# A change to a kernel

A Trainium2 kernel in Tile. Each change is traced through the code before it is run; then its result is given, and at the end why.

## The inputs

From the reference program:

~~~python
kernel_name = 'mk_adaln_d2_jaxref_r8_7e34f6'
~~~

The reference program's inputs, by name, type and shape:

~~~text
L0_attn_x: float32 [8, 256, 128]
L0_attn_W_qkv: float32 [128, 384]
L0_attn_b_qkv: float32 [384]
L0_attn_W_out: float32 [128, 128]
L0_attn_b_out: float32 [128]
L0_ffn_Wfc_s: float32 [128, 512]
L0_ffn_bfc_s: float32 [512]
L0_ffn_Wproj_s: float32 [512, 128]
L0_ffn_bproj_s: float32 [128]
L0_ffn_Wr: float32 [128, 8]
L0_ffn_Wfc: float32 [8, 128, 512]
L0_ffn_bfc: float32 [8, 512]
L0_ffn_Wproj: float32 [8, 512, 128]
L0_ffn_bproj: float32 [8, 128]
L0_c: float32 [8, 128]
L0_wmod: float32 [128, 768]
L1_attn_w_q: float32 [16, 64, 128]
L1_attn_w_k: float32 [16, 64, 128]
L1_attn_w_v: float32 [16, 64, 128]
L1_attn_w_o: float32 [128, 1024]
L1_ffn_gate_w: float32 [128, 16]
L1_ffn_gate_b: float32 [16]
L1_ffn_shared_wg: float32 [128, 64]
L1_ffn_shared_wu: float32 [128, 64]
L1_ffn_shared_wd: float32 [64, 128]
L1_ffn_experts_wg: float32 [16, 128, 64]
L1_ffn_experts_wu: float32 [16, 128, 64]
L1_ffn_experts_wd: float32 [16, 64, 128]
L1_c: float32 [8, 128]
L1_wmod: float32 [128, 768]
~~~

## The kernel

This version passes the check below. Parts that the changes do not touch are left out, as marked.

~~~python
import math
from contextlib import ExitStack
import concourse.bass as bass
import concourse.tile as tile
from concourse import mybir
from concourse.masks import make_causal_mask, make_identity
from concourse._compat import with_exitstack
F32 = mybir.dt.float32
BF16 = mybir.dt.bfloat16
I32 = mybir.dt.int32
AF = mybir.ActivationFunctionType
ALU = mybir.AluOpType
AX = mybir.AxisListType
P = 128
B, S = 8, 256
NT = B * S
TW = 512
NW = NT // TW
NTT = NT // P
# ... lines 20 to 22 left out
E0, FC = 8, 4
E1, I1 = 16, 64
EPS = 1e-5
# ... lines 26 to 33 left out
def general_path(ctx: ExitStack, tc: tile.TileContext, i: dict, out: bass.AP):
    nc = tc.nc
    const = ctx.enter_context(tc.tile_pool(name="const", bufs=1))
    w1p = ctx.enter_context(tc.tile_pool(name="w1", bufs=1))
    xp = ctx.enter_context(tc.tile_pool(name="x", bufs=1))
    lnp = ctx.enter_context(tc.tile_pool(name="ln", bufs=2))
    small = ctx.enter_context(tc.tile_pool(name="small", bufs=4))
    ps = ctx.enter_context(tc.tile_pool(name="ps", bufs=1, space=bass.MemoryType.PSUM))
    def ps_a(shape, name):
        return ps.tile(shape, F32, tag="a", bufs=3, name=name)
    def ps_b(shape, name):
        return ps.tile(shape, F32, tag="b", bufs=2, name=name)
    def ps_c(shape, name):
        return ps.tile(shape, F32, tag="c", bufs=1, name=name)
    def ps_d(shape, name):
        return ps.tile(shape, F32, tag="d", bufs=2, name=name)
# ... lines 50 to 69 left out
    w0p = l0.enter_context(tc.tile_pool(name="w0", bufs=1))
# ... lines 71 to 73 left out
    wout = load(w0p, "wout", nc.gpsimd)
# ... lines 75 to 81 left out
    eps = const.tile([P, 1], F32, name="eps")
# ... lines 83 to 106 left out
    def modulation(n):
        sc = small.tile([P, B], F32, tag="sc", name=f"sc{n}")
        nc.scalar.activation(sc, cT[n], AF.Silu)
        mp = ps_c([P, 6, B], f"mp{n}")
        for k in range(6):
            nc.tensor.matmul(out=mp[:, k, :], lhsT=wmod[n][:, bass.ts(k, P)], rhs=sc, start=True, stop=True)
        md = const.tile([P, 6, B], F32, tag=f"md{n}", name=f"md{n}")
        nc.vector.tensor_copy(md, mp)
        for k in (1, 4):
            nc.vector.tensor_scalar_add(md[:, k, :], md[:, k, :], 1.0)
        for k in (2, 5):
            neg = small.tile([P, B], F32, tag="neg", name=f"neg{n}{k}")
            sign = small.tile([P, B], F32, tag="sign", name=f"sign{n}{k}")
            g = md[:, k, :]
            nc.vector.tensor_scalar(neg, g, -1.0, None, ALU.mult)
            nc.vector.tensor_scalar(sign, g, 0.0, 2.0, ALU.is_ge, ALU.mult)
            nc.vector.tensor_tensor(neg, neg, g, ALU.max)
            nc.vector.tensor_scalar(neg, neg, 0.25, None, ALU.max)
            nc.vector.scalar_tensor_tensor(g, sign, -1.0, neg, ALU.add, ALU.mult)
        return md
    md = [modulation(n) for n in range(2)]
    def layernorm(w, m, ks, kc, tag):
        nt = TW // P
# ... lines 130 to 133 left out
        mv = small.tile([P, nt, 2], F32, tag="mv", name=f"mv{tag}")
# ... lines 135 to 137 left out
        rstd = small.tile([P, nt, 1], F32, tag="rstd", name=f"rstd{tag}")
# ... lines 139 to 154 left out
    def attention(pool, dh, project, scores, finish, layer):
# ... lines 156 to 175 left out
        def stage_transpose(b, g, part):
# ... lines 177 to 181 left out
            pt = pool.tile([P, 4, P], F32, tag="pt", bufs=3, name=f"pt{tag}")
            evacuate(pt, tp)
            state["pt", b, g, part] = pt
        def stage_values(b, g, part):
            pt = state.pop(("pt", b, g, part))
# ... lines 187 to 234 left out
    def top2_weights(pool, p, ne, tag):
        shape = [P, NTT, ne]
        rk = rank[:, E1 - ne :].unsqueeze(1).to_broadcast(shape)
        work = pool.tile(shape, F32, tag="tw", name=f"tw{tag}")
        eq = pool.tile(shape, F32, tag="teq", name=f"teq{tag}")
        sel = pool.tile(shape, F32, tag="tsel", name=f"tsel{tag}")
        best = [pool.tile([P, NTT, 1], F32, tag=f"tb{k}", name=f"tb{k}{tag}") for k in range(2)]
# ... lines 242 to 258 left out
    def router_logits(wr, ne, tag):
        lg = ps_c([P, NTT, ne], f"lg{tag}")
# ... lines 261 to 264 left out
    def gate_rows(pool, gates, tag):
        nt, ne = gates.shape[1], gates.shape[2]
# ... lines 267 to 274 left out
    with tc.tile_pool(name="at0", bufs=2) as ap0:
# ... lines 276 to 304 left out
        def finish0(b, osb):
# ... lines 306 to 308 left out
            aT = ap0.tile([P, S], F32, tag="aT", name=f"aT0_{b}")
# ... lines 310 to 314 left out
            xb = batch_cols(x, b)
# ... lines 316 to 321 left out
    with tc.tile_pool(name="ff0", bufs=2) as fp0, tc.tile_pool(name="rt0", bufs=1) as rp0:
        lg = router_logits(l0_wr, E0, "0")
        shape = [P, NTT, E0]
        pr = rp0.tile(shape, F32, name="pr0")
        red = rp0.tile([P, NTT, 1], F32, name="red0")
# ... lines 327 to 332 left out
        gates0 = top2_weights(rp0, pr, E0, "0")
# ... lines 334 to 346 left out
        def ffn0_project(w, e, hs, gb):
# ... lines 348 to 357 left out
            if e == E0:
                for j in range(TW // S):
                    b = w * (TW // S) + j
                    xb = batch_cols(x, b)
# ... lines 362 to 374 left out
    with tc.tile_pool(name="at1", bufs=2) as ap1:
# ... lines 376 to 416 left out
        def finish1(b, osb):
            aT = ap1.tile([P, NC1, S], F32, tag="aT", name=f"aT1_{b}")
# ... lines 419 to 428 left out
            xb = batch_cols(x, b)
# ... lines 430 to 433 left out
    with tc.tile_pool(name="ff1", bufs=3) as fp1, tc.tile_pool(name="rt1", bufs=1) as rp1:
        lg = router_logits(w1["gate_w"], E1, "1")
        pr = rp1.tile([P, NTT, E1], F32, name="pr1")
# ... lines 437 to 439 left out
        NP = E1 // 2
# ... lines 441 to 455 left out
        def ffn1_project(w, p, a):
# ... lines 457 to 460 left out
            if p == NP:
                t = fp1.tile([P, TW], F32, tag="t", name=f"tf1_{w}")
                nc.vector.tensor_tensor(t, h[w], outs[w], ALU.add)
                for j in range(TW // S):
                    b = w * (TW // S) + j
                    xb = batch_cols(x, b)
# ... lines 467 to 469 left out
                ot = ps_b([P, TW // P, P], f"ot_{w}")
# ... lines 471 to 482 left out
def fast_path(ctx: ExitStack, tc: tile.TileContext, i: dict, out: bass.AP, bad: bass.AP):
    nc = tc.nc
    const = ctx.enter_context(tc.tile_pool(name="const", bufs=1))
    w1p = ctx.enter_context(tc.tile_pool(name="w1", bufs=1))
    xp = ctx.enter_context(tc.tile_pool(name="x", bufs=1))
    lnp = ctx.enter_context(tc.tile_pool(name="ln", bufs=2))
    small = ctx.enter_context(tc.tile_pool(name="small", bufs=4))
# ... lines 490 to 493 left out
    w0p = l0.enter_context(tc.tile_pool(name="w0", bufs=1))
    ap0 = l0.enter_context(tc.tile_pool(name="at0", bufs=2))
    pp_scope = ExitStack()
    pp = pp_scope.enter_context(tc.tile_pool(name="ps0", bufs=2, space=bass.MemoryType.PSUM))
    def ps_ln(shape, name):
        return pp.tile(shape, F32, tag="p", name=name)
# ... lines 500 to 503 left out
    TT = TW // P
# ... lines 505 to 516 left out
    wout = load(w0p, "wout", nc.sync)
# ... lines 518 to 521 left out
    g12 = xp.tile([P, NTT, 2], F32, name="g12")
# ... lines 523 to 525 left out
    eps = const.tile([P, 1], F32, name="eps")
# ... lines 527 to 530 left out
    allb = const.tile([P, P], BF16, name="allb")
# ... lines 532 to 549 left out
    before = const.tile([P, P], BF16, name="before")
# ... lines 551 to 573 left out
    GB, GA, SB, CB, BG, SA, CA = range(7)
# ... lines 575 to 579 left out
    def modulation(n):
        mp = ps_ln([P, 7, B], f"mp{n}")
        for k, what in enumerate((SA, CA, GA, SB, CB, GB)):
            nc.tensor.matmul(
                out=mp[:, what, :], lhsT=wmod[n][:, bass.ts(k, P)], rhs=silu_c[n], start=True, stop=True
            )
        m = md[n]
        nc.vector.tensor_copy(m[:, SA:, :], mp[:, SA:, :])
        nc.vector.tensor_scalar_add(m[:, CA, :], m[:, CA, :], 1.0)
        nc.vector.tensor_copy(m[:, 0:BG, :], mp[:, 0:BG, :])
    def finish_modulation(n):
        m = md[n]
        nc.vector.tensor_scalar_add(m[:, CB, :], m[:, CB, :], 1.0)
        for k in (GA, GB):
            neg = small.tile([P, B], F32, tag="neg", name=f"neg{n}{k}")
            sign = small.tile([P, B], F32, tag="sign", name=f"sign{n}{k}")
            g = m[:, k, :]
            nc.vector.tensor_scalar(neg, g, -1.0, None, ALU.mult)
            nc.vector.tensor_scalar(sign, g, 0.0, 2.0, ALU.is_ge, ALU.mult)
            nc.vector.tensor_tensor(neg, neg, g, ALU.max)
            nc.vector.tensor_scalar(neg, neg, 0.25, None, ALU.max)
            nc.vector.scalar_tensor_tensor(g, sign, -1.0, neg, ALU.add, ALU.mult)
        nc.vector.tensor_scalar(m[:, BG, :], m[:, GA, :], bout, None, ALU.mult)
    def rows_of(n, m):
        rp = ps_ln([7 * B, P], f"mr{n}")
        nc.tensor.transpose(rp, m.rearrange("p k b -> p (k b)"), ident)
        rows = small.tile([7 * B, P], F32, tag="mrows", bufs=2, name=f"mrows{n}")
        nc.vector.tensor_copy(rows, rp)
        rd = dram.tile([7, B, P], F32, name=f"mrd{n}")
        nc.sync.dma_start(out=rd.rearrange("k b p -> (k b) p"), in_=rows)
        return rd
    def spread(t, rd, first, n):
        nc.sync.dma_start(
            out=t.rearrange("p k b c -> p (k b c)"),
            in_=rd[first : first + n].rearrange("k b c -> (k b c)").partition_broadcast(P),
        )
    mdb0 = w0p.tile([P, 4, B, P], F32, name="mdb0")
    def layernorm_steps(w, m, ks, kc, tag, ps_, tokens=None):
        measure, normalise, modulate = layernorm_parts(w, m, ks, kc, tag, ps_, tokens)
# ... lines 619 to 622 left out
    def layernorm_parts(w, m, ks, kc, tag, ps_, tokens=None, tiles=range(TT)):
        kept = []
        nt = len(tiles)
        by_power = tag.startswith(('0', '1a0'))
        def measure():
            st = small.tile([P, nt, 6], F32, tag="st", name=f"st{tag}")
            mv = small.tile([P, nt, 2], F32, tag="mv", name=f"mv{tag}")
            for k, j in enumerate(tiles):
                nc.vector.bn_stats(st[:, k, :], x[w][:, j, :])
            for k in range(nt):
# ... lines 633 to 639 stand in the diff
            rstd, mv = kept.pop(), kept.pop()
            if not by_power:
                nc.scalar.activation(rstd, mv[:, :, 1:2], AF.Sqrt, bias=eps)
                nc.vector.reciprocal(rstd, rstd)
            xn = lnp.tile([P, nt, P], F32, tag="xn", name=f"xn{tag}")
            for k, j in enumerate(tiles):
                nc.vector.tensor_scalar(
                    xn[:, k, :], x[w][:, j, :], mv[:, k, 0:1], rstd[:, k, :], ALU.subtract, ALU.mult
                )
            kept.append(xn)
        def modulate():
# ... lines 651 to 660 left out
            if tokens:
                tokens(w, xn)
        return [measure, normalise, modulate]
    def of_batches(rows, w):
        return rows[:, bass.ts(w, 2), :].unsqueeze(2).to_broadcast([P, 2, 2, P])
# ... lines 666 to 670 left out
    def batch_cols(tiles, b):
        return tiles[b * S // TW][:, bass.ds(b * S % TW, S)]
    def batch_tokens(b):
        return x[b // 2][:, bass.ts(b % 2, 2), :]
    def judge(r):
        g = good[:, 0 : r.shape[1]]
        nc.vector.scalar_tensor_tensor(g, r, R_MIN, g, ALU.is_ge, ALU.mult)
        nc.vector.scalar_tensor_tensor(g, r, R_MAX, g, ALU.is_le, ALU.mult)
    def causal(pt):
        nc.gpsimd.affine_select(
            out=pt, in_=pt, compare_op=ALU.is_ge, fill=0.0, base=0,
            pattern=[[0, pt.shape[1]], [1, P]], channel_multiplier=-1,
        )
# ... lines 684 to 686 left out
                scores(*units[n])
                also(n)
            if n >= lag:
                values(*units[n - lag])
# ... lines 691 to 697 stand in the diff
        work = pool.tile(shape, F32, tag="tw", name=f"tw{tag}")
        eq = pool.tile(shape, F32, tag="teq", name=f"teq{tag}")
        top = pool.tile([P, shape[1], 1], F32, tag="ttop", name=f"ttop{tag}")
        for k in range(2):
            src = p if k == 0 else work
            nc.vector.tensor_reduce(best[:, :, k : k + 1], src, AX.X, ALU.max)
            nc.vector.tensor_tensor(eq, src, best[:, :, k : k + 1].to_broadcast(shape), ALU.is_equal)
            nc.vector.tensor_tensor(eq, eq, rk, ALU.mult)
# ... lines 706 to 712 stand in the diff
            self.pool, self.tag, self.ne, self.nt, self.nd = pool, tag, ne, nt, nd
            self.cap = cap = nt * P
            self.placed = 0
            f32 = lambda shape, name: pool.tile(shape, F32, name=f"{name}{tag}")
            self.s12 = f32([P, nt, 2, ne], "s12")
            self.slot = f32([P, nt, 2], "slot")
            self.region = f32([P, ne], "region")
            self.seen = pool.tile([P, nt + 1, ne], BF16, name=f"seen{tag}")
            self.yidx = pool.tile([P, nt, 2], I32, name=f"yidx{tag}")
            self.rowi = pool.tile([P, nd], I32, name=f"rowi{tag}")
            self.widx = pool.tile([P, nd], I32, name=f"widx{tag}")
            self.xs = dram.tile([ne * cap, P], F32, name=f"xs{tag}")
            self.ys = dram.tile([(ne + nd) * P, P], F32, name=f"ys{tag}")
            nc.gpsimd.tensor_scalar(self.region, num[:, :ne], float(cap), 0.0, ALU.mult, ALU.add)
            nc.gpsimd.memset(self.seen[:, 0, :], 0.0)
        def tmp(self, shape, name, dt=F32, bufs=2):
            return self.pool.tile(shape, dt, tag=name, bufs=bufs, name=f"{name}{self.tag}_{self.n}")
        def clear(self, zero):
            m = zero.shape[1]
            self.fill = nc.sync.dma_start(
                out=self.xs.rearrange("(p a) c -> p (a c)", p=P).rearrange("p (n m) -> p n m", m=m),
                in_=zero.unsqueeze(1).to_broadcast([P, self.ne * self.cap // m, m]),
            ).ins
            self.scatters = []
        def place(self, *args):
            for _ in self.place_steps(*args):
                pass
        def place_steps(self, first, nt, tokens, ps_):
            n = self.n = self.placed
            self.placed += 1
            ne = self.ne
            shape = [P, nt, ne]
# ... lines 745 to 757 stand in the diff
            nc.vector.tensor_tensor(pick, s, at.unsqueeze(2).to_broadcast([P, nt, 2, ne]), ALU.mult)
            slot = self.slot[:, bass.ds(first, nt)]
            nc.vector.tensor_reduce(slot, pick, AX.X, ALU.add)
            idx = self.tmp([P, nt, 2], "idx", I32)
# ... lines 762 to 772 stand in the diff
            if len(self.scatters) + 1 < 2 * self.nt:
                if self.scatters:
                    tc.declare_no_dep(ins, group=group, reason="different rows")
                    tc.add_manual_dep(ins, self.fill.name, WAIT, reason="rows are cleared first")
# ... lines 777 to 781 left out
        def tables(self, *args):
            for _ in self.tables_steps(*args):
                pass
        def tables_steps(self, ps_, rows):
            ne, nd, cap = self.ne, self.nd, self.cap
            self.n = "t"
            once = lambda shape, name: self.tmp(shape, name, bufs=1)
            cnt = ps_([P, ne], f"cnt{self.tag}")
            nc.tensor.matmul(out=cnt, lhsT=allb, rhs=self.seen[:, self.nt, :], start=True, stop=True)
# ... lines 791 to 793 left out
            more = once([P, ne, nm], "more")
            nc.vector.tensor_tensor(
                more, cnt.unsqueeze(2).to_broadcast([P, ne, nm]), steps.unsqueeze(1).to_broadcast([P, ne, nm]),
                ALU.is_gt,
            )
            nmore = once([P, ne, 1], "nmore")
            nc.vector.tensor_reduce(nmore, more, AX.X, ALU.add)
            first = once([P, ne, 1], "first")
# ... lines 802 to 812 left out
            on_ = once([P, nd, ne], "on_")
            nc.vector.tensor_tensor(
                on_, tiles.unsqueeze(2).to_broadcast([P, nd, ne]), first_r.to_broadcast([P, nd, ne]), ALU.is_ge
            )
            expert = once([P, nd, 1], "expert")
            nc.vector.tensor_reduce(expert, on_, AX.X, ALU.add)
            nc.vector.tensor_tensor(on_, on_, begin.to_broadcast([P, nd, ne]), ALU.mult)
            row = once([P, nd, 1], "row")
            nc.vector.tensor_reduce(row, on_, AX.X, ALU.max)
# ... lines 822 to 825 left out
            nc.vector.tensor_scalar(self.rowi, rown, float(P), float(ne * cap - P), ALU.add, ALU.min)
            wnum = -float(P)
            if rows:
# ... lines 829 to 833 left out
            yield
            nt = self.s12.shape[1]
            shape = [P, nt, 2, ne]
            picks = once(shape, "picks")
            q = once([P, nt, 2], "q")
            s12, slot = self.s12, self.slot
            nc.vector.tensor_tensor(
# ... lines 841 to 846 stand in the diff
            nc.vector.tensor_scalar(jump, jump, float((ne - 1) * P), None, ALU.add)
# ... lines 848 to 853 stand in the diff
            nc.vector.tensor_tensor(far, far, jumps, ALU.mult)
            nc.vector.tensor_tensor(slot, slot, far, ALU.add)
            nc.vector.scalar_tensor_tensor(slot, q, float(P) / cap, slot, ALU.mult, ALU.add)
            nc.vector.tensor_copy(self.yidx, slot)
        def row_starts(self, d, n):
            _, starts = nc.values_load_multi_w_load_instructions(
                self.rowi[0:1, d : d + n], engines=[mybir.EngineType.SP], min_val=0,
                max_val=self.ne * self.cap - P,
# ... lines 862 to 864 left out
        def load_rows(self, xg, d, r=None):
            r = self.row_starts(d, 1)[0] if r is None else r
            nc.sync.dma_start(out=xg, in_=self.xs[bass.ds(r, P), :])
        def load_weights(self, wt, packed, d):
            nc.gpsimd.indirect_dma_start(
                out=wt, out_offset=None, in_=packed,
                in_offset=bass.IndirectOffsetOnAxis(ap=self.widx[:, d : d + 1], axis=0),
            )
        def gather(self, yg, j):
            for k in range(2):
                nc.gpsimd.indirect_dma_start(
                    out=yg[:, k, :], out_offset=None, in_=self.ys[:, :],
                    in_offset=bass.IndirectOffsetOnAxis(ap=self.yidx[:, j, k : k + 1], axis=0),
                )
    measure, normalise, modulate = layernorm_parts(0, md[0], SA, CA, "0a0", ps_ln)
    measure()
    modulation(0)
# ... lines 882 to 888 left out
    SPANS0 = ((0, 2), (2, 2), (4, 2), (6, 1), (7, 1))
    most = xp.tile([P, 1], F32, name="most")
    st0 = {}
    def project0(b):
# ... lines 893 to 899 left out
        for j in range(4):
            nc.scalar.activation(
                qm[:, j, :], qk[:, 0, :], AF.Identity, bias=jb[:, j : j + 1], scale=jm[:, j : j + 1]
            )
        st0["qk", b] = qm, k
    def project_v0(b):
        hb = batch_cols(h, b)
        vp = ps_ln([P, 2, P], f"vp0_{b}")
# ... lines 908 to 911 left out
        nc.vector.tensor_tensor(
            vm[b % 3].rearrange("p k a (m c) -> p k (a m) c", m=2)[:, :, :, 0:D0],
            vp.rearrange("p k (h d) -> p k h d", d=D0),
            bv.rearrange("p (h d) -> p h d", d=D0).unsqueeze(1).to_broadcast([P, 2, H, D0]), ALU.add,
        )
    def scores0(b, u, between):
        qm, k = st0["qk", b]
        pt = ap0.tile([P, 4, 512], F32, tag="pt", bufs=4, name=f"pt0_{b}_{u}")
        cols = bass.ts(u // 2, P)
        for half in range(2):
            sc = pp.tile([P, 2, 512], F32, tag="s", name=f"sc0_{b}_{u}_{half}")
            for n in range(2):
                r = bass.ts(2 * half + n, 32)
                rhs = qm[r, bass.ts(u, 2), :] if u < 2 else qm[r, :, P:]
                nc.tensor.matmul(
                    out=sc[:, n, :].rearrange("p (a q) -> p a q", q=rhs.shape[2]), lhsT=k[r, cols], rhs=rhs,
# ... lines 928 to 938 stand in the diff
    def values0(b, u):
        v = vm[b % 3]
        pt = st0.pop(("pt", b, u))
        if u == 0:
            st0["o", b] = pp.tile([P, 2, S], F32, tag="o", name=f"o0_{b}")
        o = st0["o", b]
        for n in range(2 if u < 2 else 4):
            j = 2 * u + n if u < 2 else n
            for g in range(4):
                q = bass.ds(0, S) if u < 2 else bass.ds(P, P)
                nc.tensor.matmul(
                    out=o[bass.ts(g, 32), j // 2, q], lhsT=v[:, u // 2, 2 * g + j // 2, bass.ds(24 * (j % 2), 32)],
                    rhs=pt[:, g, bass.ts(n, S if u < 2 else P)],
                    start=(u == 0 and n == 0), stop=(u == 2 and n == 3), skip_group_check=True,
                )
    def normalise0(b):
        o = st0.pop(("o", b))
        ot = ap0.tile([P, 2, S // 32, 32], F32, tag="ot", bufs=1, name=f"ot0_{b}")
        nc.vector.transpose(ot.rearrange("p s k c -> p (s k c)"), o.rearrange("p s q -> p (s q)"))
        r = rs0[:, b]
        nc.vector.reciprocal(r, ot[:, :, :, 16:18])
        at = ap0.tile([P, S // 32, 2, 2, D0], F32, tag="t", name=f"at0_{b}")
        for s in range(2):
            nc.vector.tensor_tensor(
                at[:, :, s], ot[:, s, :, 0:16].rearrange("p k (m d) -> p k m d", m=2),
                r[:, s].unsqueeze(3).to_broadcast([P, S // 32, 2, D0]), ALU.mult,
            )
        aT = ap0.tile([P, S], F32, tag="aT", name=f"aT0_{b}")
        nc.vector.transpose(aT, at.rearrange("p k s m d -> p (k s m d)"))
        st0["aT", b] = aT
    def add_bias(w):
        nc.vector.tensor_tensor(by_batch(x[w]), by_batch(x[w]), of_batches(mdb0[:, BG - 1], w), ALU.add)
    def finish0(b):
        aT = st0.pop(("aT", b))
        xb = batch_tokens(b)
# ... lines 974 to 983 stand in the diff
    def norm0(bs):
        kept = []
        name = f"0b{bs[0]}"
        def tokens():
            ht = tokens0[bs] = ap0.tile([P, 2 * bs[1], P], F32, tag="ht", bufs=2, name=f"ht{name}")
            nc.gpsimd.tensor_tensor(by_batch(ht), by_batch(kept[0]), rows_of_span(mdb0[:, CB - 1], bs), ALU.mult)
            nc.gpsimd.tensor_tensor(by_batch(ht), by_batch(ht), rows_of_span(mdb0[:, SB - 1], bs), ALU.add)
        first = 2 * (bs[0] % 2)
        return [
            *layernorm_parts(
                bs[0] // 2, md[0], SB, CB, name, ps_ln, lambda w, xn: kept.append(xn),
                range(first, first + 2 * bs[1]),
            ),
            tokens,
        ]
    def route0(bs):
        nt = 2 * bs[1]
        first = 2 * bs[0]
        ts = bass.ds(first, nt)
        name = f"0_{bs[0]}"
        shape = [P, nt, E0]
        lg = ps_ln(shape, f"lg{name}")
# ... lines 1006 to 1035 stand in the diff
            for k in range(2):
                c = 2 * half + k
                nc.tensor.matmul(out=hp[:, k, :], lhsT=wsh[:, bass.ts(c, P)], rhs=h[w], start=True, stop=True)
            for k in range(2):
                c = 2 * half + k
# ... lines 1041 to 1052 stand in the diff
            for c in range(FC):
                nc.tensor.matmul(
                    out=y[:, j, :], lhsT=hs[:, c, bass.ts(j, P)], rhs=wsh[:, bass.ds(WF + c * P, P)],
# ... lines 1056 to 1061 stand in the diff
        if w == 2:
            yield
        nc.vector.tensor_tensor(x[w], x[w], t, ALU.add)
    NTI = E0 + (2 * NT - 2) // P
    places = (("vm0", 1), ("vm1", 1), ("vm2", 1), ("qm", 2), ("qm", 2))
    tl = {}
    def fetch_weights0(n):
        tag, bufs = places[n % 5]
        wt = tl["w", n] = ap0.tile([P, WPK], F32, tag=tag, bufs=bufs, name=f"wt_{n}")
        if n < E0:
            nc.sync.dma_start(out=wt, in_=i["wpk"][bass.ts(n, P), :])
        else:
            z0.load_weights(wt, i["wpk"], n - E0)
    def fetch_rows0(n):
        xg = tl["x", n] = ap0.tile([P, P], F32, tag="xg", bufs=6, name=f"xg_{n}")
        if n < E0:
            if n < len(wst):
                tl["w", n] = wst[n]
            nc.sync.dma_start(out=xg, in_=z0.xs[bass.ds(n * z0.cap, P), :])
        else:
            z0.load_rows(xg, n - E0)
    def turn0(n):
        xT_ps = ps_ln([P, P], f"xT_{n}")
        nc.tensor.transpose(xT_ps, tl.pop(("x", n)), ident)
        xT = tl["xT", n] = ap0.tile([P, P], F32, tag="xT", bufs=2, name=f"xTs_{n}")
        nc.vector.tensor_copy(xT, xT_ps)
    def hidden0(n):
        xT, wt = tl.pop(("xT", n)), tl["w", n]
        hp = pp.tile([P, FC, P], F32, tag="s", name=f"hp_{n}")
        hs = tl["hs", n] = ap0.tile([P, FC, P], F32, tag="hst", bufs=3, name=f"hst_{n}")
# ... lines 1092 to 1095 left out
    def tile_project0(n):
        hs, wt = tl.pop(("hs", n)), tl.pop(("w", n))
        y = pp.tile([P, P], F32, tag="o", name=f"yt_{n}")
        for c in range(FC):
# ... lines 1100 to 1106 stand in the diff
    def gather0(pool, b, j):
        if j == 0:
            tl["yg", b] = pool.tile([P, 2, 2, P], F32, tag="yg", bufs=3, name=f"yg_{b}")
        z0.gather(tl["yg", b][:, j], 2 * b + j)
    def combine0(pool, b):
        yg = tl.pop(("yg", b))
        t = pool.tile([P, 2, P], F32, tag="t", name=f"tc_{b}")
        for j in range(2):
            g = g12[:, 2 * b + j, :]
            nc.vector.tensor_scalar(t[:, j, :], yg[:, j, 0, :], g[:, 0:1], None, ALU.mult)
            nc.vector.scalar_tensor_tensor(t[:, j, :], yg[:, j, 1, :], g[:, 1:2], t[:, j, :], ALU.mult, ALU.add)
        nc.vector.tensor_tensor(t, t, gb0[:, b : b + 1, :].to_broadcast([P, 2, P]), ALU.mult)
        xb = batch_tokens(b)
        nc.vector.tensor_tensor(xb, xb, t, ALU.add)
    early, ends, behind = {}, {}, {}
    def at(n, *steps):
        early.setdefault(n, []).extend(steps)
    def at_end(n, *steps):
        ends.setdefault(n, []).extend(steps)
    def at_head(n, head, step):
        behind.setdefault(n, {}).setdefault(head, []).append(step)
    def one(steps):
# ... lines 1129 to 1137 stand in the diff
        n = 6 * w - 6
        at_end(n, measure)
        at(n + 1, normalise)
        at_end(n + 3, modulate)
        at_end(n + 8, lambda w=w: add_bias(w))
    for b in range(B - 1):
        at_end(3 * b + 4, lambda b=b: normalise0(b))
        if b < B - 2:
            at(3 * b + 6, lambda b=b: finish0(b))
        else:
            at_end(3 * b + 5, lambda b=b: finish0(b))
    ways = {}
    for bs in SPANS0[:3]:
        n = 3 * sum(bs) + 3
        measure, normalise, modulate, tokens = norm0(bs)
        go = ways[bs] = one(route0(bs))
        at(n, measure)
        at_end(n, normalise)
# ... lines 1156 to 1168 stand in the diff
    clear_vm(1)
    other_constants()
    zero = ap0.tile([P, 512], F32, tag="hst", bufs=3, name="zero")
    nc.gpsimd.memset(zero, 0.0)
    clear_vm(2)
    z0 = Sorted(xp, "0", E0, NTT, (2 * NT - 2) // P)
    z1 = Sorted(xp, "1", E1, 3 * TT, ND1)
    gates = ap0.tile([P, NTT, 32], F32, bufs=1, name="gates")
    rs0 = ap0.tile([P, B, 2, S // 32, 2], F32, bufs=1, name="rs0")
    wst = []
    def set_up():
        rd0 = rows_of(0, md[0])
        spread(mdb0, rd0, GA, 4)
        spread(gb0.unsqueeze(1), rd0, GB, 1)
# ... lines 1183 to 1187 left out
        z0.clear(zero)
        z1.clear(zero)
        for e in range(E0 - 3):
            wst.append(ap0.tile([P, WPK], F32, bufs=1, name=f"wst{e}"))
            nc.sync.dma_start(out=wst[e], in_=i["wpk"][bass.ts(e, P), :])
        nc.gpsimd.memset(gates, 0.0)
        nc.gpsimd.memset(gates[:, :, E0 : E0 + 1], 1.0)
# ... lines 1195 to 1205 left out
        if n > 1:
            values0(*divmod(n - 2, 3))
        for step in ends.pop(n, ()):
            step()
# ... lines 1210 to 1267 stand in the diff
        if n + 1 < NTI:
            turn0(n + 1)
        if n < NTI:
# ... lines 1271 to 1278 stand in the diff
        gather0(ap0, 0, j)
    shared_hidden0(3)
    shared_project0(3)
    combine0(ap0, 0)
    for step in layernorm_parts(0, md[1], SA, CA, "1a0", ps_ln, tiles=range(2)):
        step()
    one(shared_add0(3))()
# ... lines 1286 to 1288 left out
    lp = l1.enter_context(tc.tile_pool(name="l1", bufs=2))
# ... lines 1290 to 1295 left out
    gates1 = lp.tile([P, TT, E1], F32, bufs=1, name="gates1")
    last12 = lp.tile([P, TT, 2, E1], F32, bufs=1, name="last12")
    on = lp.tile([P, 4, 32], F32, bufs=1, name="on")
# ... lines 1299 to 1314 left out
    def project_v1(b, u):
        hb = batch_cols(h, b)
        half, j = divmod(u, 2)
        if j == 0:
            st1["v", b, half] = lp.tile([P, 2, 512], F32, tag="v", bufs=3, name=f"v1_{b}_{half}")
# ... lines 1320 to 1325 left out
    def scores1(b, u, between):
        q, k = st1.pop(("q", b, u)), st1.pop(("k", b, u))
        for m in range(2):
            c = 2 * u + m
            sc = pp.tile([P, 2, 512], F32, tag="s", name=f"sc1_{b}_{c}")
            pt = lp.tile([P, 2, 384], F32, tag="pt", bufs=4, name=f"pt1_{b}_{c}")
# ... lines 1332 to 1382 left out
    def normalise1(b, u):
        aT = st1["ou", b]
        nc.vector.tensor_tensor(aT[:, :, u, :], aT[:, :, u, :], st1["rb", b][:, :, u, :], ALU.mult)
    def spread_last():
        aT = st1["ou", B - 1]
# ... lines 1388 to 1395 left out
    def finish1(b):
        aT = st1.pop(("ou", b))
        shape = [P, 2, P]
# ... lines 1399 to 1405 left out
        xb = batch_tokens(b)
# ... lines 1407 to 1411 left out
    tokens1 = {}
    def norm1(bs):
        kept = []
        name = f"{bs[0]}_{bs[1]}"
        def tokens():
            ht = tokens1[bs] = lp.tile([P, 2 * bs[1], P], F32, tag="ht", name=f"ht1_{name}")
            nc.gpsimd.tensor_tensor(by_batch(ht), by_batch(kept[0]), rows_of_span(mdb1[:, CB], bs), ALU.mult)
            nc.gpsimd.tensor_tensor(by_batch(ht), by_batch(ht), rows_of_span(mdb1[:, SB], bs), ALU.add)
# ... lines 1420 to 1423 left out
        return [
# ... lines 1425 to 1428 left out
            tokens, add_h,
        ]
    def route1(bs):
        nt = 2 * bs[1]
        t = bass.ds(2 * bs[0], nt)
        name = f"1_{bs[0]}"
        shape = [P, nt, E1]
        lg = ps_ln(shape, f"lg{name}")
        for j in range(nt):
            c = bass.ts(2 * (bs[0] % 2) + j, P)
            nc.tensor.matmul(out=lg[:, j, :], lhsT=h[bs[0] // 2][:, c], rhs=w1["gate_w"], start=True, stop=True)
        p = lp.tile(shape, F32, tag="pr", name=f"p{name}")
        nc.vector.tensor_tensor(p, lg, gate_b.unsqueeze(1).to_broadcast(shape), ALU.add)
        nc.scalar.activation(p, p, AF.Exp, scale=-1.0)
        yield
        nc.vector.tensor_scalar(p, p, 1.0, None, ALU.add)
        nc.vector.reciprocal(p, p)
        sparse = bs[0] < 2 * LAST
        part = bass.ds(2 * (bs[0] % 2), nt)
        s = z1.s12[:, t] if sparse else last12[:, part]
        g = g12_1[:, t]
        yield from top2_steps(lp, p, s, g, name)
        yield
        red = lp.tile([P, nt, 1], F32, tag="red", name=f"red{name}")
        nc.vector.tensor_tensor(red, g[:, :, 0:1], g[:, :, 1:2], ALU.add)
        nc.vector.reciprocal(red, red)
# ... lines 1455 to 1461 stand in the diff
    NQ = (E1 + ND1) // 4
    starts = []
    def fetch_rows1(m):
        xg = sq["x", m] = lp.tile([P, 4, P], F32, tag="xg", bufs=4, name=f"xg1_{m}")
        if m < E1 // 4:
            nc.sync.dma_start(
                out=xg, in_=z1.xs.rearrange("(e r) c -> r e c", r=z1.cap)[0:P, bass.ts(m, 4), :]
            )
        else:
            for t in range(4):
                z1.load_rows(xg[:, t, :], 4 * m + t - E1, starts.pop(0))
    def find_rows1(m):
        starts.extend(z1.row_starts(4 * m - E1, 4))
    def fetch_weights1(m):
        tag, n = {4: ("wt", 2), 5: ("wt", 2), 9: ("rb", 1)}.get(m, ("v", 3))
        wt = sq["w", m] = lp.tile([P, 4, WD1], F32, tag=tag, bufs=n, name=f"wt1_{m}")
        for t in range(4):
            d = 4 * m + t - E1
            if t == 0:
                _, rs = nc.values_load_multi_w_load_instructions(
                    z1.widx[0:1, d : d + 4], engines=[mybir.EngineType.SP], min_val=0, max_val=(E1 - 1) * P,
                    skip_runtime_bounds_check_because="an expert's number, 128 times",
                )
            nc.sync.dma_start(out=wt[:, t, :], in_=i["wpk1"][bass.ds(rs[t], P), :])
    def weights1(m, t):
        rows = bass.ts(t % 2, I1)
        if m < E1 // 4:
# ... lines 1489 to 1529 left out
    NP = E1 // 2
# ... lines 1531 to 1534 left out
    def gate_rows(k):
# ... lines 1536 to 1543 left out
        for half in range(2):
            if k == 0:
                gp1[half] = lp.tile([P, NP // 2, 2, S], F32, tag="ou", name=f"gp_{half}")
# ... lines 1547 to 1605 left out
            sums[w] = lp.tile([P, TT, P], F32, tag="ht", name=f"tc1_{w}")
# ... lines 1607 to 1638 left out
    for j in range(2):
        at_head(0, 1 + 2 * j, lambda j=j: gather(2, j))
        at_head(1, 1 + 2 * j, lambda j=j: gather(3, j))
    at_end(1, lambda: combine(2))
    at_end(2, lambda: combine(3))
    for w in range(1, NW):
        n = 8 * w
        if w > 1:
            for k in range(4):
                at_head(n - 13 + k, 3, lambda w=w, k=k: gather(2 * w + k // 2, k % 2))
            at_end(n - 9, lambda w=w: combine(2 * w))
            at_end(n - 8, lambda w=w: combine(2 * w + 1))
        measure, normalise, modulate = first_norm(w)
        n -= 7 if w > 1 else 6
        at_end(n, measure)
        at(n + 1, normalise)
        at_end(n + 1, modulate)
    for b in range(B - 1):
        n = 4 * b + 6 if b < B - 2 else N - 1
        at(n, *[lambda b=b, u=u: normalise1(b, u) for u in range(4)])
        at_end(n, lambda b=b: finish1(b))
    for bs in ((0, 2), (2, 2), (4, 1), (5, 1)):
        n = 4 * sum(bs) + 2
        measure, normalise, modulate, tokens, add = norm1(bs)
        go = one(route1(bs))
        at_end(n, measure)
        at(n + 1, normalise)
        at_end(n + 1, modulate, tokens)
# ... lines 1667 to 1677 stand in the diff
    at_end(29, tables, lambda: fetch_weights1(4), lambda: fetch_weights1(5))
    at_end(30, *[lambda m=m: fetch_rows1(m) for m in range(4)], *[lambda m=m: find_rows1(m) for m in range(4, NQ)],
          lambda: fetch_weights1(6))
    for n in range(N):
# ... lines 1682 to 1702 left out
    go6, go7 = (one(route1((b, 1))) for b in (B - 2, B - 1))
# ... lines 1704 to 1711 left out
    project_tiles(0)
    fetch_weights1(7)
    turn1(3)
    project_tiles(1)
# ... lines 1716 to 1722 stand in the diff
    hidden1(4)
    turn1(5)
    norms[0][1]()
    turn1(6)
# ... lines 1727 to 1730 left out
    go6()
# ... lines 1732 to 1737 left out
    go6()
# ... lines 1739 to 1744 left out
    go6()
# ... lines 1746 to 1814 left out
def adaln_two_layers(tc: tile.TileContext, i: dict, out: bass.AP):
    nc = tc.nc
    with tc.tile_pool(name="flag", bufs=1) as fp:
# ... lines 1818 to 1895 left out
~~~

## The check

Each version is built for the chip and then run in the instruction-level simulator with its race detector on. The run must end, and the outputs must be finite and agree with the reference within bounds. A version can fail by a data race, a semaphore race, a deadlock, NaN or inf, wrong values, a read of memory that it has not written, or a refusal by the build. The simulator fills memory that was never written with NaN and refuses most reads of bytes that still belong to an earlier tile. Tile gives a tile its slot at its first write; tiles of one tag take their slots in the order in which the code first writes them, while other ready work may be reordered; a deadlock over slots is found when the kernel is built.

## Change 1, to the kernel above

~~~diff
--- before.py
+++ after.py
@@ -633,7 +633,7 @@
                 nc.vector.bn_aggr(mv[:, k, :], st[:, k, :])
             rstd = small.tile([P, nt, 1], F32, tag="rstd", name=f"rstd{tag}")
             if by_power:
-                nc.gpsimd.tensor_tensor(rstd, mv[:, :, 1:2], eps.unsqueeze(1).to_broadcast([P, nt, 1]), ALU.add)
+                nc.vector.tensor_scalar(rstd, mv[:, :, 1:2], EPS, None, ALU.add)
                 nc.gpsimd.tensor_tensor(rstd, rstd, minus_half.unsqueeze(1).to_broadcast([P, nt, 1]), ALU.pow)
             kept.extend((mv, rstd))
         def normalise():
@@ -691,7 +691,7 @@
     def top2(*args):
         for step in top2_steps(*args):
             pass
-    def top2_steps(pool, p, s12, best, tag):
+    def top2_steps(pool, p, s12, best, tag, out_of_it=-4.0):
         shape = list(p.shape)
         ne = shape[2]
         rk = rank[:, E1 - ne :].unsqueeze(1).to_broadcast(shape)
@@ -706,7 +706,7 @@
             nc.vector.tensor_reduce(top, eq, AX.X, ALU.max)
             nc.vector.tensor_tensor(s12[:, :, k, :], rk, top.to_broadcast(shape), ALU.is_equal)
             if k == 0:
-                nc.vector.scalar_tensor_tensor(work, s12[:, :, 0, :], -4.0, p, ALU.mult, ALU.add)
+                nc.vector.scalar_tensor_tensor(work, s12[:, :, 0, :], out_of_it, p, ALU.mult, ALU.add)
                 yield
     class Sorted:
         def __init__(self, pool, tag, ne, nt, nd):
@@ -745,13 +745,21 @@
             s = self.s12[:, bass.ds(first, nt)]
             m = self.tmp(shape, "m", BF16)
             nc.vector.tensor_tensor(m, s[:, :, 0, :], s[:, :, 1, :], ALU.add)
-            seen = self.seen[:, first : first + nt + 1, :]
-            for j in range(nt):
-                nc.gpsimd.tensor_tensor(seen[:, j + 1, :], seen[:, j, :], m[:, j, :], ALU.add)
+            seen = self.seen[:, first, :]
+            more = self.tmp([P, ne], "mall")
+            nc.vector.tensor_reduce(more, m.rearrange("p j e -> p e j"), AX.X, ALU.add)
+            nc.vector.tensor_tensor(self.seen[:, first + nt, :], seen, more, ALU.add)
             yield
             rk = ps_(shape, f"rk{self.tag}_{n}")
             nc.tensor.matmul(out=rk, lhsT=before, rhs=m, start=True, stop=False)
-            nc.tensor.matmul(out=rk, lhsT=allb, rhs=seen[:, 0:nt, :], start=False, stop=True)
+            nc.tensor.matmul(
+                out=rk, lhsT=allb, rhs=seen.unsqueeze(1).to_broadcast(shape), start=False, stop=False
+            )
+            for j in range(1, nt):
+                nc.tensor.matmul(
+                    out=rk[:, j:, :], lhsT=allb, rhs=m[:, j - 1 : j, :].to_broadcast([P, nt - j, ne]), start=False,
+                    stop=(j == nt - 1), skip_group_check=True,
+                )
             at = self.tmp(shape, "at")
             nc.vector.tensor_tensor(at, rk, self.region.unsqueeze(1).to_broadcast(shape), ALU.add)
             pick = self.tmp([P, nt, 2, ne], "pick")
@@ -762,11 +770,10 @@
             nc.vector.tensor_copy(idx, slot)
             for j in range(nt):
                 for k in range(2):
-                    if j or k:
-                        yield
+                    yield
                     self.apart(nc.gpsimd.indirect_dma_start(
                         out=self.xs[:, :], out_offset=bass.IndirectOffsetOnAxis(ap=idx[:, j, k : k + 1], axis=0),
-                        in_=tokens[:, j, :], in_offset=None,
+                        in_=tokens()[:, j, :], in_offset=None,
                     ).ins)
         def apart(self, ins):
             group = f"scatters{self.tag}"
@@ -841,6 +848,7 @@
                 picks, s12, self.region.unsqueeze(1).unsqueeze(1).to_broadcast(shape), ALU.mult
             )
             nc.vector.tensor_reduce(q, picks, AX.X, ALU.add)
+            yield
             jump = once([P, 1, ne], "jump")
             nc.vector.tensor_scalar(jump, self.region.unsqueeze(1), -float(P) / cap, None, ALU.mult)
             nc.vector.scalar_tensor_tensor(jump, first_r, float(P), jump, ALU.mult, ALU.add)
@@ -848,6 +856,7 @@
             nc.vector.tensor_tensor(picks, s12, jump.unsqueeze(1).to_broadcast(shape), ALU.mult)
             jumps = once([P, nt, 2], "jumps")
             nc.vector.tensor_reduce(jumps, picks, AX.X, ALU.add)
+            yield
             nc.vector.tensor_tensor(slot, slot, q, ALU.subtract)
             far = once([P, nt, 2], "far")
             nc.vector.tensor_scalar(far, slot, float(P), None, ALU.is_ge)
@@ -928,11 +937,12 @@
                     start=True, stop=True,
                 )
             nc.scalar.activation(pt[:, bass.ts(half, 2), :], sc, AF.Exp)
-            w = pt[:, bass.ts(half, 2), :].rearrange("p g q -> p (g q)")
-            if u < 2:
-                causal(w.rearrange("p (a q) -> p a q", q=S)[:, :, 0:P])
-            else:
-                causal(w.rearrange("p (a q) -> p a q", q=P))
+            if (b, u) == (B - 1, 2):
+                causal(pt[:, bass.ts(half, 2), :].rearrange("p g (a q) -> p (g a) q", q=P))
+            elif half == 1 and u == 2:
+                causal(pt.rearrange("p g (a q) -> p (g a) q", q=P))
+            elif half == 1:
+                causal(pt.rearrange("p g (a q) -> p (g a) q", q=S)[:, :, 0:P])
             for step in between.get(half, ()):
                 step()
         st0["pt", b, u] = pt
@@ -974,10 +984,13 @@
         shape = [P, 2, P]
         y = ps_ln(shape, f"y0_{b}")
         for j in range(2):
-            nc.tensor.matmul(out=y[:, j, :], lhsT=aT[:, bass.ts(j, P)], rhs=wout, start=True, stop=True)
-        t = ap0.tile(shape, F32, tag="t", name=f"t0_{b}")
-        nc.vector.tensor_tensor(t, y, mdb0[:, GA - 1, b : b + 1, :].to_broadcast(shape), ALU.mult)
-        nc.vector.tensor_tensor(xb, xb, t, ALU.add)
+            nc.tensor.matmul(
+                out=y[:, j, :], lhsT=aT[:, bass.ts(j, P)], rhs=mdb0[:, GA - 1, b, :], start=True, stop=True
+            )
+        nc.vector.tensor_tensor(xb, xb, y, ALU.add)
+    def scale_wout():
+        rows = mdb0[:, GA - 1]
+        nc.gpsimd.tensor_tensor(rows, rows, wout.unsqueeze(1).to_broadcast([P, B, P]), ALU.mult)
     def rows_of_span(rows, bs):
         return rows[:, bass.ds(*bs), :].unsqueeze(2).to_broadcast([P, bs[1], 2, P])
     tokens0 = {}
@@ -1006,30 +1019,27 @@
         for j in range(nt):
             c = bass.ts((first + j) % TT, P)
             nc.tensor.matmul(out=lg[:, j, :], lhsT=h[bs[0] // 2][:, c], rhs=wr, start=True, stop=True)
-        p = ap0.tile(shape, F32, tag="pr", name=f"p{name}")
-        red = ap0.tile([P, nt, 1], F32, tag="red", name=f"red{name}")
-        nc.vector.tensor_reduce(red, lg, AX.X, ALU.max)
-        nc.vector.tensor_tensor(p, lg, red.to_broadcast(shape), ALU.subtract)
-        nc.scalar.activation(p, p, AF.Exp)
+        s = z0.s12[:, ts]
+        yield from top2_steps(ap0, lg, s, g12[:, ts], name, -1e30)
+        yield from z0.place_steps(first, nt, lambda: tokens0[bs], ps_ln)
+    def gates0(first, nt):
+        ts = bass.ds(first, nt)
+        g = g12[:, ts]
+        name = f"g0_{first}"
+        th = ap0.tile([P, nt, 1], F32, tag="red", name=f"th{name}")
+        nc.vector.tensor_tensor(th, g[:, :, 0:1], g[:, :, 1:2], ALU.subtract)
+        nc.scalar.activation(th, th, AF.Tanh, scale=0.5)
         yield
-        s = z0.s12[:, ts]
-        g = g12[:, ts]
-        yield from top2_steps(ap0, p, s, g, name)
-        yield from z0.place_steps(first, nt, tokens0[bs], ps_ln)
-    def gates0(bs):
-        nt = 2 * bs[1]
-        ts = bass.ds(2 * bs[0], nt)
-        g = g12[:, ts]
-        name = f"g0_{bs[0]}"
-        red = ap0.tile([P, nt, 1], F32, tag="red", name=f"red{name}")
-        nc.vector.tensor_tensor(red, g[:, :, 0:1], g[:, :, 1:2], ALU.add)
-        nc.vector.reciprocal(red, red)
-        nc.vector.tensor_tensor(g, g, red.to_broadcast([P, nt, 2]), ALU.mult)
-        pick = ap0.tile([P, nt, 2, E0], F32, tag="pickg", name=f"pick{name}")
+        nc.vector.tensor_scalar(g[:, :, 0:1], th, 0.5, 0.5, ALU.mult, ALU.add)
+        nc.vector.tensor_scalar(g[:, :, 1:2], th, -0.5, 0.5, ALU.mult, ALU.add)
+        pick = ap0.tile([P, nt, 2, E0], F32, tag="pickg", bufs=1, name=f"pick{name}")
         nc.vector.tensor_tensor(pick, z0.s12[:, ts], g.unsqueeze(3).to_broadcast([P, nt, 2, E0]), ALU.mult)
         nc.vector.tensor_tensor(gates[:, ts, 0:E0], pick[:, :, 0, :], pick[:, :, 1, :], ALU.add)
     hid0 = {}
     def shared_hidden0(w):
+        for _ in shared_hidden_steps0(w):
+            pass
+    def shared_hidden_steps0(w):
         hs = hid0[w] = ap0.tile([P, FC, TW], F32, tag="pt", bufs=4, name=f"hs0_{w}")
         for half in range(FC // 2):
             hp = pp.tile([P, 2, TW], F32, tag="s", name=f"hp0_{w}_{half}")
@@ -1041,12 +1051,16 @@
                 nc.scalar.activation(
                     hs[:, c, :], hp[:, k, :], AF.Gelu_apprx_tanh, bias=wsh[:, WB + c : WB + c + 1]
                 )
+            yield
     def turn_gates0(w):
         gp = ps_ln([P, P], f"gp0_{w}")
         nc.tensor.transpose(gp, gates[:, bass.ts(w, TT), :].rearrange("p j e -> p (j e)"), ident)
         gT = hid0["g", w] = ap0.tile([P, P], F32, tag="gT", bufs=2, name=f"gT0_{w}")
         nc.vector.tensor_copy(gT, gp)
     def shared_project0(w):
+        for _ in shared_project_steps0(w):
+            pass
+    def shared_project_steps0(w):
         hs, gT = hid0.pop(w), hid0.pop(("g", w))
         y = hid0["y", w] = pp.tile([P, TT, P], F32, tag="o", name=f"ysh_{w}")
         for j in range(TT):
@@ -1056,6 +1070,7 @@
                     start=(c == 0), stop=False,
                 )
             nc.tensor.matmul(out=y[:, j, :], lhsT=gT, rhs=bp32[:, j, :], start=False, stop=True)
+            yield
     def shared_add0(w):
         t = ap0.tile([P, TT, P], F32, tag="hst", bufs=3, name=f"sh_{w}")
         nc.vector.tensor_tensor(by_batch(t), by_batch(hid0.pop(("y", w))), of_batches(gb0, w), ALU.mult)
@@ -1100,7 +1115,7 @@
             nc.tensor.matmul(
                 out=y, lhsT=hs[:, c, :], rhs=wt[:, bass.ds(WF + c * P, P)], start=(c == 0), stop=(c == FC - 1)
             )
-        tag, bufs = (("aT", 2), ("ot", 1))[n % 2]
+        tag, bufs = (("aT", 2), ("k", 2))[n % 2]
         ysb = ap0.tile([P, P], F32, tag=tag, bufs=bufs, name=f"ysb_{n}")
         nc.vector.tensor_copy(ysb, y)
         nc.sync.dma_start(out=z0.ys[bass.ts(n, P), :], in_=ysb)
@@ -1129,9 +1144,13 @@
         return lambda: next(steps, None)
     def apart_on_gpsimd():
         nc.gpsimd.memset(most, P - 0.5)
+    def scatter(go, times):
+        for _ in range(times):
+            apart_on_gpsimd()
+            go()
     N0 = 3 * B
-    at_end(3, lambda: add_bias(0), lambda: modulation(1))
-    at_end(4, lambda: finish_modulation(1))
+    at_end(3, lambda: modulation(1))
+    at_end(4, lambda: finish_modulation(1), lambda: add_bias(0), lambda: scale_wout())
     at_end(7, lambda: rd1.append(rows_of(1, md[1])))
     for w in range(1, NW):
         measure, normalise, modulate = layernorm_parts(w, md[0], SA, CA, f"0a{w}", ps_ln)
@@ -1156,13 +1175,15 @@
         at(n + 1, modulate, tokens)
         at_end(n + 1, go)
         at(n + 2, go)
-        at_end(n + 2, go)
         if bs[0] < 4:
-            at_end(n + 3, go)
-            for k in range(7):
-                at_head(n + 4 + k // 2, k % 2, go)
-            at(n + 5, lambda bs=bs: gates0(bs))
-            at_end(n + 7, lambda bs=bs: turn_gates0(bs[0] // 2))
+            at(n + 3, go)
+            for k, unit in enumerate((4, 4, 5, 5, 6, 7, 8, 8)):
+                at_head(n + unit, k % 2, go if k % 2 else lambda go=go: scatter(go, 1))
+        else:
+            at_end(n + 2, go)
+    first_gates, last_gates = one(gates0(0, 8)), one(gates0(8, 8))
+    at_end(20, first_gates)
+    at(22, first_gates)
     project0(0)
     project_v0(0)
     finish_modulation(0)
@@ -1210,58 +1231,66 @@
     go4 = ways[SPANS0[2]]
     norm6, norm7 = norm0(SPANS0[3]), norm0(SPANS0[4])
     go6, go7 = one(route0(SPANS0[3])), one(route0(SPANS0[4]))
-    def scatter(go, times):
-        for _ in range(times):
-            apart_on_gpsimd()
-            go()
+    hides = [one(shared_hidden_steps0(w)) for w in range(3)]
+    projects = [one(shared_project_steps0(w)) for w in range(3)]
     norm6[0]()
-    norm6[1]()
     values0(B - 1, 1)
     values0(B - 1, 2)
-    go4()
-    scatter(go4, 7)
+    norm6[1]()
+    scatter(go4, 3)
+    normalise0(B - 1)
     norm6[2]()
-    norm6[3]()
     for n in range(len(wst), E0):
         fetch_weights0(n)
-    go6()
-    normalise0(B - 1)
-    shared_hidden0(0)
-    go6()
+    hides[0]()
     finish0(B - 1)
     norm7[0]()
     go6()
+    turn_gates0(0)
+    hides[0]()
     norm7[1]()
-    shared_project0(0)
+    go6()
+    projects[0]()
     norm7[2]()
+    norm6[3]()
+    scatter(go4, 2)
+    projects[0]()
+    go7()
+    go6()
     norm7[3]()
-    go6()
-    scatter(go6, 3)
+    projects[0]()
+    projects[0]()
     go7()
-    shared_hidden0(1)
+    scatter(go4, 3)
+    scatter(go6, 4)
+    hides[1]()
     go7()
+    scatter(go7, 4)
+    turn_gates0(1)
+    hides[1]()
     one(shared_add0(0))()
-    go7()
-    shared_hidden0(2)
-    go7()
-    scatter(go7, 3)
     for n in range(6):
         fetch_rows0(n)
-    for bs in SPANS0[2:]:
-        gates0(bs)
-    shared_project0(1)
-    turn_gates0(2)
     tables = one(z0.tables_steps(ps_ln, True))
+    for _ in range(4):
+        projects[1]()
     tables()
     for n in range(E0, E0 + 2):
         fetch_weights0(n)
+    last_gates()
+    hides[2]()
+    last_gates()
+    hides[2]()
+    turn_gates0(2)
     one(shared_add0(1))()
-    judge(rs0.rearrange("p b s k m -> p (b s k m)"))
-    turn_gates0(3)
-    shared_project0(2)
-    tables()
+    for _ in range(4):
+        projects[2]()
+    turn0(0)
     last_add = one(shared_add0(2))
-    turn0(0)
+    later = {
+        1: tables, 2: tables, 3: tables, 4: last_add, 5: last_add, 7: lambda: turn_gates0(3),
+        6: lambda: judge(rs0.rearrange("p b s k m -> p (b s k m)")),
+    }
     for n in range(NTI + 1):
         if n + 6 < NTI:
             fetch_rows0(n + 6)
@@ -1271,8 +1300,8 @@
             hidden0(n)
         if n:
             tile_project0(n - 1)
-        if n in (3, 5):
-            last_add()
+        if n in later:
+            later[n]()
         if len(wst) <= n - 1 and n + 4 < NTI:
             fetch_weights0(n + 4)
     for j in range(2):
@@ -1455,7 +1484,7 @@
         nc.vector.tensor_tensor(g, g, red.to_broadcast([P, nt, 2]), ALU.mult)
         if sparse:
             yield
-            yield from z1.place_steps(2 * bs[0], nt, tokens1[bs], ps_ln)
+            yield from z1.place_steps(2 * bs[0], nt, lambda: tokens1[bs], ps_ln)
         else:
             nc.vector.tensor_tensor(s, s, g.unsqueeze(3).to_broadcast([P, nt, 2, E1]), ALU.mult)
             nc.vector.tensor_tensor(gates1[:, part], s[:, :, 0, :], s[:, :, 1, :], ALU.add)
@@ -1667,11 +1696,11 @@
         at(n + 2, go)
         at_end(n + 2, go, go, go, go)
         at_end(n + 3, go)
-        for k in range(4 * bs[1] - 1):
+        for k in range(4 * bs[1]):
             if bs[0] < 5:
                 at_head(n + 4 + k // 2, 1 + 2 * (k % 2), go)
             else:
-                at_head(n + 4, 1 + k, go)
+                at_head(n + 4, k, go)
         if bs[0] < 5:
             at_end(n + 7, add)
     tables = one(z1.tables_steps(ps_ln, True))
@@ -1716,7 +1745,8 @@
     fetch_weights1(8)
     hidden1(2)
     turn1(4)
-    tables()
+    for _ in range(3):
+        tables()
     hidden1(3)
     norms[0][0]()
     project_tiles(2)
~~~

### Trace

1. Hunks in order.
 - `measure`: eps added on VectorE with the immediate `EPS`.
 - `top2_steps`: new constant `out_of_it`.
 - `place_steps`: `seen` written once per span through new tag "mall"; `rk` built by more matmuls; a yield before every scatter; `tokens()` read late.
 - `tables_steps`: two more yields.
 - `scores0`: `causal` over all of `pt`.
 - `finish0`: `rhs` becomes `mdb0[:, GA - 1, b, :]`; `scale_wout` is new.
 - `route0`, `gates0`: raw logits, Tanh gates; "red" [P,8,1], "pickg" bufs=1.
 - Shared expert: generators.
 - `tile_project0`: tag "ot" becomes "k", bufs 2.
 - Layer 0 schedule and tail reordered; `later` is new.
 - Layer 1: lambda tokens, one more head, `tables` three times.

2. `measure`. `rstd` and `mv[:, :, 1:2]` are both [P,nt,1] in SBUF, and the scalar is an immediate. The pow on GpSimd still follows through `rstd`.

3. Does each reader of `seen` find a written row? Layer 0 spans have first = 0, 4, 8, 12, 14 and nt = 4, 4, 4, 2, 2. Writes land on rows 4, 8, 12, 14, 16. Reads take `self.seen[:, first, :]`, rows 0 (memset), 4, 8, 12, 14, and the table reads row 16. Layer 1 has first 0, 4, 8, 10, so writes fall on 4, 8, 10, 12 and the table reads 12. The skipped rows have no reader. The sum goes to F32 "mall" and is stored to BF16 as a count of at most 16, which is exact.

4. `rk`, nt=4. The first matmul has start=True over all [P,4,ne]; the second adds the earlier spans. Trips j=1, 2, 3 add m[0] to tiles 1..3, m[1] to tiles 2..3, m[2] to tile 3, which is the old running prefix. nt=2 has j=1 only, with stop. The Trainium skill's PSUM page says a matmul without `first_mm` adds where the bit is set; the first one set it for every column. Only the sub-region matmuls carry `skip_group_check=True`. How the group check treats a stop on part of a group is not shown; `values0` also stops on a sub-region but skips the check throughout, so this stays a small risk.

5. `route0`. `lg` is PSUM. In `nc.vector.tensor_tensor(eq, src, best...)` only `src` is PSUM; `work` = s12·(-1e30) + lg likewise has one PSUM input. For unchosen experts the product is a zero, so lg survives. All `lg` reads precede the first yield, so its "p" slot is not held over. Gates: 0.5 + 0.5·tanh((a-b)/2) equals exp(a)/(exp(a)+exp(b)), the old renormalised pair.

6. Generator counts. `route0` takes call 1 (logits, first pick), call 2 (second pick, seen), call 3 (rk, idx), then 2·nt scatters. Spans (0,2) and (2,2): `at_end(n+1)`, `at(n+2)`, `at(n+3)` and eight heads make 11 = 3+8. For (2,2), n=15 and the last head is at 23; the values after the loop begin at unit 22, so the loop reaches 23. Span (4,2) has n=21: three calls by the end of 23, then 3+2+3 = 8 scatters. go6 has three calls plus 4; go7 likewise. The total is 8+8+8+4+4 = 32 = 2·16, matching `apart`.

7. Is `self.n` or an "idx" slot mixed up by interleaving? go6 call 3 precedes go7 call 2, so names are made under 3, then 4. "idx" has two bufs: go7's idx comes in call 3, after `scatter(go4, 3)` finished go4. `m` of go7 likewise comes after go6 read its own.

8. Does "ht" (bufs=2) deadlock? Holders are (4,2), then (6,1) in the slot of (2,2), then (7,1) at `norm7[3]()`, which needs the slot of (4,2). The last three go4 scatters stand later in the code. They need ht of (4,2), idx and the fill, none of which depends on the new ht. The blocked write may therefore be overtaken by these ready scatters, and no cycle forms. xn: batch 6 and batch 7 occupy two bufs; the older one was read by the tokens of (4,2) before.

9. "o" and "hst". y2 holds one of two "o" slots until `last_add` at n=4; yt tiles use the other. sh_2 follows hst_4 in tag order. hst_4 and sh_2 wait for hst_1 and hst_2, whose projects need only the second "o" slot. The old call at n=3 already required yt_1 while y2 was live, so slots come from what is free rather than by strict rotation. No cycle.

10. `finish0`. mdb0 row GA-1=0 holds gate[b,c] in every partition; times wout[p,c] it gives the scaled matrix, and aT^T times it is the old product. `scale_wout` is at_end(4); the first reader, `finish0(0)`, is at(6). Old `add_bias(0)` read mdb0 at 3, so the spread came before. Row BG is separate and untouched. The new add has one PSUM input.

11. `causal`. u<2: [P,8,256] sliced to 128, the same blocks as two halves of 4. u=2: 16 blocks of 128. (B-1,2) goes per half. Both halves' exp are written by half 1, before `st0["pt"]` is set.

12. Gates and shared expert. first_gates at 20 and 22 needs tiles 0..7, picked by step 17. last_gates follows go7 call 2. `turn_gates0(0)` and (1) come after 22, (2) after last_gates, (3) at n=7, before `shared_project0(3)`. Hides are called 2 each, projects 4 each, and hides precede pops. gT needs two live at most.

13. `tables`: 1+3 calls for three yields in both layers. widx and rowi stand before the first yield; yidx is done at n=3, and gathers start after the loop.

14. Layer 1: six calls, then 2·nt scatters; heads 4·bs[1] = 8, 8, 4, 4. The last span uses heads 0..3 of unit 30. Whether `scores1` serves head 0 lies in left-out lines. fetch_rows1 is at_end(30), after them.

15. Tag "k": its declaration in `project0` is left out; the write itself is [P,128] and comes after the attention.

16. Weighing: no printed line yields a fault. The riskiest new access is the late ht of batch 7, closed by the go4 scatters' independence from it; the `rk` group check and head 0 remain unseen. The forecast is a pass.

Verdict before the run: it passes the check (chance of passing: 75 in 100).

### Result

The version deadlocked.

~~~text
DeadlockException: Deadlock detected!
Tile ht0b7_1516 (needed by I-1517, InstTensorTensor from kernel.py::1002) is waiting for a slot of tag 'ht' of pool 'at0' (bufs=2); all of that tag's slots are held by ht0b4_1248, ht0b6_1477.
Tile idx0_4_1582 (needed by I-1583, InstTensorCopy from kernel.py::770) is waiting for a slot of tag 'idx' of pool 'x' (bufs=2); all of that tag's slots are held by idx0_2_1346, idx0_3_1514.
If the tiles on a line above must be live at the same time, raise bufs= for their tag or give some of them another tag.
  line 1922, in kernel: with tile.TileContext(nc) as tc:
~~~

## Trying a fix

On the first line of the message `ht0b7`, the tokens of span (7,1), cannot be first written because `ht0b4` and `ht0b6` hold both "ht" slots. The last readers of `ht0b4` are the eight scatters of `go4`. The changed tail issues 3+2 of them before `norm7[3]()` and the last `scatter(go4, 3)` after it, so that write stands ahead of the reads that must free its slot. Step 8 counted on those scatters overtaking it; the still held `ht0b4` and `idx0_2` show that they did not finish. Line two follows: `idx0_4` waits on `idx0_2` (`go4`) and `idx0_3` (`go6`), whose remaining scatters also stand behind that write. A repair must put all `go4` scatters before `norm7[3]()`, as before the change. Moving the call needs no space, whereas a third "ht" buffer would. The printed layer 1 spans finish their scatters before reuse.

~~~diff
--- before.py
+++ after.py
@@ -1258,9 +1258,9 @@
     go7()
     go6()
+    scatter(go4, 3)
     norm7[3]()
     projects[0]()
     projects[0]()
     go7()
-    scatter(go4, 3)
     scatter(go6, 4)
     hides[1]()
~~~

All eight scatters of `go4` now precede the first write of `ht0b7`, so `ht0b4` and `idx0_2` can be released without any overtaking, and `idx0_4` finds a slot. The number of scatters stays 32, and no tile grows. The build had traced the whole kernel before this message, but races and values have not been simulated yet; the partial accumulation in `rk` and the left-out lines are the remaining risks. A pass is likely. Chance of passing: 77 in 100.

The patched version stopped with an error in the simulator.

~~~text
RuntimeError: Attempt to read from psum tensor rk0_0_781 but that data is in the middle of an accumulation group. 
~~~

### A second try, on top of the first

The first fault is gone: the build no longer reports a deadlock, and the run reaches a second fault that it hid. The message names `rk0_0`, the `rk` of layer 0's first span (first=0, nt=4), whose reader is the sum into `at`. Step 4 left this group check open. The first matmul opens the group over tiles 0..3, the one with `seen` has stop=False, and the only stop, at j=3, writes `rk[:, 3:, :]` under `skip_group_check=True`. At least tile 0 is therefore never stopped. The change set this off: the old full-width `seen` matmul carried stop=True. One repair is a checked stop over all of `rk`. Issuing `seen` last with stop=True supplies it, leaves no check looser, and alters no sum. Layer 1 shares these lines.

~~~diff
--- before.py
+++ after.py
@@ -753,12 +753,12 @@
             rk = ps_(shape, f"rk{self.tag}_{n}")
             nc.tensor.matmul(out=rk, lhsT=before, rhs=m, start=True, stop=False)
-            nc.tensor.matmul(
-                out=rk, lhsT=allb, rhs=seen.unsqueeze(1).to_broadcast(shape), start=False, stop=False
-            )
             for j in range(1, nt):
                 nc.tensor.matmul(
                     out=rk[:, j:, :], lhsT=allb, rhs=m[:, j - 1 : j, :].to_broadcast([P, nt - j, ne]), start=False,
-                    stop=(j == nt - 1), skip_group_check=True,
+                    stop=False, skip_group_check=True,
                 )
+            nc.tensor.matmul(
+                out=rk, lhsT=allb, rhs=seen.unsqueeze(1).to_broadcast(shape), start=False, stop=True
+            )
             at = self.tmp(shape, "at")
             nc.vector.tensor_tensor(at, rk, self.region.unsqueeze(1).to_broadcast(shape), ALU.add)
~~~

The opening and closing matmuls now both cover all of `rk` under the check, as in the version before the change, so the read into `at` finds a closed group. The partial matmuls in between add onto columns whose bits the first one set, and the counts are small integers, so order does not matter. No slot changes. What remains is a race or a wrong value later in the run, which the early stop hid; a pass is still likely. Chance of passing: 77 in 100.

The patched version passed the check.

The first run confirms the order repair: the build no longer deadlocks. The second confirms both hunks together, in the simulator and not on a chip; the `seen` hunk was never tested alone. The patch cures both faults and keeps the change; it gives up only the later place of three `go4` scatters. "The printed layer 1 spans finish their scatters before reuse" rests partly on left-out lines that serve the heads. The first try's "must" is too strong: the message also offers more `bufs` or another tag, and neither was tried.

## Why change 1 failed

Under `tc.manual_schedule()`, a slot must not depend on work that the code places behind the first write waiting for it on the same engine: Tile may reorder other ready work, but there it lets nothing overtake. The old tail ran `scatter(go4, 7)` before either later `ht` write.

For the second fault, a group that a checked matmul opens must be stopped by a checked matmul before it is read. The old full-width stop ensured that. The Trainium skill's PSUM page gives `last_mm` no observable effect on hardware, so the stop concerns the check.

On a chip. The build stops while the instructions are being ordered, so no program exists and nothing reaches a chip.

The trace in hindsight. Step 8 found the exact place and closed it wrongly: "The blocked write may therefore be overtaken by these ready scatters, and no cycle forms." It had the right holders and saw that three `go4` scatters stand later. It then took permission to reorder ready work as a guarantee, without asking whether GpSimd instructions behind a blocked write on the same engine would be passed. Under `tc.manual_schedule()`, the printed tail, with bufs=2, was enough to rank this as the likely failure; the old tail pointed the same way.

Step 7 is right that in code order `idx` of `go7` follows the end of `go4`, but that order helps only if those scatters get out. Step 16 rested the pass on step 8.

Step 4 named the second fault as a small risk, but its parallel with `values0` was weak: there every matmul skips the check, while here a checked matmul opens the group. The patched version closes it with a checked one.

To carry over. When a change delays the last readers of a rotating tile, count the live tiles of that tag at each later first write in code order. If the release must come from instructions written after that write on the same engine, do not rely on the scheduler to let them overtake under `tc.manual_schedule()`. When a matmul group that a checked matmul opens is split, see that a checked stop still closes it before the read.
